# A change to a kernel

A Trainium2 kernel in Tile. Each change is traced through the code before it is run; then its result is given, and at the end why.

## The inputs

From the reference program:

~~~python
kernel_name = 'mk_gnn_ffn_d1_gnn_r8_1ae234'
~~~

The reference program's inputs, by name, type and shape:

~~~text
x: float32 [6250, 512]
src: int32 [100000]
dst: int32 [100000]
edge_attr_8: float32 [100000, 8]
L0_gnn_Wq: float32 [512, 512]
L0_gnn_bq: float32 [512]
L0_gnn_Wk: float32 [512, 512]
L0_gnn_bk: float32 [512]
L0_gnn_Wv: float32 [512, 512]
L0_gnn_bv: float32 [512]
L0_gnn_Wo: float32 [512, 512]
L0_gnn_bo: float32 [512]
L0_ffn_Wa: float32 [3, 160, 160]
L0_ffn_ba: float32 [3, 160]
L0_ffn_Ws: float32 [3, 160, 160]
L0_ffn_bs: float32 [3, 160]
~~~

## The kernel

This version passes the check below. Parts that the changes do not touch are left out, as marked.

~~~python
import math
from contextlib import ExitStack
import concourse.bass as bass
import concourse.tile as tile
from concourse import mybir
from concourse.ap import dram_disjoint_views
from concourse._compat import with_exitstack
F32 = mybir.dt.float32
I32 = mybir.dt.int32
AF = mybir.ActivationFunctionType
OP = mybir.AluOpType
AX = mybir.AxisListType
ET = mybir.EngineType
PSUM = bass.MemoryType.PSUM
DRAM = bass.MemoryType.DRAM
P = 128
# ... lines 17 to 19 left out
LOB = 17
OFF = 2048
LOM = (1 << LOB) - 1
ROW = 9
GB = 4
TK = 256
LA = 6
CAP = [34] + [25, 24, 23, 22, 21, 21, 20, 20, 20, 19, 19, 19] + [18] * 5 + [17] * 4 + [16] * 5 \
    + [15] * 5 + [14] * 4 + [13] * 4 + [12] * 3 + [11] * 3 + [10, 9, 8]
PART = 12
CG = 16
# ... lines 31 to 34 left out
):
    nc = tc.nc
    N, D = x.shape
    E = src.shape[0]
    H = edge_attr.shape[1]
    DK = D // H
    KC = D // P
    GE = Wa.shape[1]
    assert D == 512 and H == 8 and GE == 160
    NB = -(-N // P)
    NP = NB * P
    CE = -(-E // P)
    REM = E - (P - 1) * CE
    LO = 1024
# ... lines 49 to 52 left out
    LASTR = N - (NB - 1) * P
    const = ctx.enter_context(tc.tile_pool(name="const", bufs=1))
    dram = ctx.enter_context(tc.tile_pool(name="dram", bufs=1, space=DRAM))
    def ctile(shape, name, dt=F32, pool=const):
        return pool.tile(shape, dt, tag=name, name=name)
    iota_i = ctile([P, P], "iota_i", I32)
    nc.gpsimd.iota(iota_i, pattern=[[1, P]], base=0, channel_multiplier=0)
    part_i = ctile([P, 1], "part_i", I32)
    nc.gpsimd.iota(part_i, pattern=[[0, 1]], base=0, channel_multiplier=1)
    iota = ctile([P, P], "iota")
    nc.vector.tensor_copy(iota, iota_i)
    part = ctile([P, 1], "part")
    nc.vector.tensor_copy(part, part_i)
    ident = ctile([P, P], "ident")
    nc.vector.tensor_scalar(ident, iota, part, None, op0=OP.is_equal)
# ... lines 68 to 70 left out
    xx_d = ctile([NP, 2 * D], "xx_d", pool=dram)
# ... lines 72 to 77 left out
    nid = ctile([P, NB], "nid", I32)
# ... lines 79 to 81 left out
    def gather(dst_t, table, idx):
        nc.gpsimd.indirect_dma_start(
            out=dst_t, out_offset=None, in_=table,
            in_offset=bass.IndirectOffsetOnAxis(ap=idx, axis=0))
# ... lines 86 to 108 left out
    nc.gpsimd.iota(wgt_i, pattern=[[0, 4], [-1, 16]], base=16, channel_multiplier=0)
# ... lines 110 to 121 left out
    def sort_all(bufs, nh, nl, sgn, alt, psum, tick):
# ... lines 123 to 136 left out
        for d in range(1, nh.bit_length()):
            for j0 in range(0, nj, 4):
                j1 = min(j0 + 4, nj)
                pt = psum.tile([P, 4 * P], F32, tag="st", name="st")
# ... lines 141 to 143 left out
                nc.vector.tensor_tensor(
                    hv[1 - cur][:, j0 * nh:j1 * nh].rearrange("p (j h) -> p j h", h=nh),
                    pt[:, :(j1 - j0) * nh].rearrange("p (j h) -> p j h", h=nh),
                    sgn[:, d - 1, None, :nh].to_broadcast([P, j1 - j0, nh]), op=OP.mult)
# ... lines 148 to 153 left out
            for j0 in range(0, nj, 4):
                j1 = min(j0 + 4, nj)
                pt = psum.tile([P, 4 * P], F32, tag="st", name="st")
                for j in range(j0, j1):
                    nc.tensor.transpose(pt[:nh, (j - j0) * P:(j - j0 + 1) * P],
                                        hv[cur][:, j * nh:(j + 1) * nh], ident)
                nc.vector.tensor_copy(lv[1 - cur][:, j0 * P:j1 * P], pt[:nh, :(j1 - j0) * P])
# ... lines 161 to 165 left out
                tick()
        return lv[cur]
    with tc.tile_pool(name="sort", bufs=1, side="right") as sp, \
            tc.tile_pool(name="node", bufs=1, side="right") as wp, \
# ... lines 170 to 192 stand in the diff
        alt = ctile([P, 1], "alt", pool=sp)
        nc.vector.tensor_scalar(alt, alt_i, -2.0, 1.0, op0=OP.mult, op1=OP.add)
        gray = ctile([P, P], "gray", I32, pool=sp)
        nc.vector.tensor_scalar(gray, iota_i, 1, None, op0=OP.logical_shift_right)
        nc.vector.tensor_tensor(gray, gray, iota_i, op=OP.bitwise_xor)
        sgn = ctile([P, 7, P], "sgn", pool=sp)
        bit = ctile([P, 7, P], "bit", I32, pool=sp)
# ... lines 200 to 202 left out
        nc.vector.tensor_scalar(sgn, bit, -2.0, 1.0, op0=OP.mult, op1=OP.add)
        SG = 7
        NG = -(-NB // SG)
        xts = {}
        mean, rstd, shft = [ctile([P, NG * SG], nm, pool=wp) for nm in ("mean", "rstd", "shft")]
        if NB * P > N:
            nc.gpsimd.memset(rstd, 1.0)
            nc.gpsimd.memset(mean, 0.0)
        def nrows(b):
            return min(P, N - b * P)
        def load_x(b):
            xts[b] = np2.tile([P, D], F32, tag="xt", name="xt", bufs=3 * SG)
            nc.sync.dma_start(xts[b][:nrows(b)], x[b * P:b * P + nrows(b)])
        for b in range(SG):
            load_x(b)
# ... lines 218 to 234 stand in the diff
            g0, g1 = g * SG, min(g * SG + SG, NB)
            nc.scalar.activation(rstd[:, g0:g1], rstd[:, g0:g1], AF.Sqrt, bias=eps, scale=1.0 / D)
        def group_rstd(g):
            g0, g1 = g * SG, min(g * SG + SG, NB)
            nc.vector.reciprocal(rstd[:, g0:g1], rstd[:, g0:g1])
            nc.vector.tensor_tensor(shft[:, g0:g1], mean[:, g0:g1], rstd[:, g0:g1], op=OP.mult)
# ... lines 241 to 247 stand in the diff
        def turn(b, xn):
            r = nrows(b)
            pt = nps.tile([P, KC, P], F32, tag="tr", name="tr")
            for c in range(KC):
                nc.tensor.transpose(pt[:, c, :r], xn[:r, c * P:(c + 1) * P], ident[:r, :r])
            xnT = np2.tile([P, KC, P], F32, tag="xnT", name="xnT", bufs=3)
            nc.scalar.copy(xnT[:, :, :r], pt[:, :, :r])
            return xnT
        def node_work():
            xn, xnT = {}, {}
            group_rstd(0)
            for b in range(3):
                xn[b] = norm(b)
            xnT[0] = turn(0, xn.pop(0))
            yield
            seen = SG
            loaded = 2 * SG
            for b in range(NB):
                r = nrows(b)
# ... lines 267 to 273 stand in the diff
                        nc.tensor.matmul(pm[:r], xnT[b][:, c, :r], wkv[nm_][:, c, :],
                                         start=(c == 0), stop=(i == 1 and c == KC - 1))
                        if c < KC - 1 or i == 0:
                            yield
                    if i == 0:
                        nc.tensor.matmul(pm[:r], row1[:, :r], bkr, start=False, stop=True)
                        yield
                    nc.scalar.copy(kvt[:r, i * D:(i + 1) * D], pm[:r])
                nc.sync.dma_start(kv_d[b * P:b * P + r], kvt[:r])
                del xnT[b]
                if b + 3 < NB:
                    xn[b + 3] = norm(b + 3)
                for _ in range(3 if seen < b + 2 * SG else 1):
                    if seen < NB:
                        stats(seen)
                        if seen % SG == SG - 1 or seen == NB - 1:
                            group_sd(seen // SG)
# ... lines 291 to 293 left out
                            loaded += 1
                if b == 3:
                    group_rstd(1)
                elif (b + 6) % SG == 0 and 2 <= (b + 6) // SG < NG:
# ... lines 298 to 310 stand in the diff
                nc.gpsimd.memset(dt_, 0)
            nc.sync.dma_start(bt[:P - 1, :c1 - c0], full[:, c0:c1])
            nc.sync.dma_start(dt_[:P - 1, :c1 - c0], dfull[:, c0:c1])
            if last:
                r0 = (P - 1) * CE + c0
                nc.sync.dma_start(bt[P - 1:, :last], edge_attr[r0:r0 + last].rearrange(
                    "(p c) h -> p c h", p=1))
                nc.sync.dma_start(dt_[P - 1:, :last], dst[r0:r0 + last].rearrange(
# ... lines 319 to 325 stand in the diff
        def other_work():
            zr = ctile([P, 2 * D], "zr", pool=wp)
            nc.gpsimd.memset(zr, 0.0)
            if N < NP:
                nc.sync.dma_start(xx_d[N:], zr[:NP - N])
            nc.sync.dma_start(rec_d[0:1, :], zr[0:1, :ROW])
            yield
            chunks = list(range(0, CE, CB))
            cur = load_edges(chunks[0])
            for i in range(6):
# ... lines 336 to 354 stand in the diff
            nc.sync.dma_start(bvt, on_all(bv, 0, D))
            nc.sync.dma_start(bqr, bq.rearrange("(o n) -> o n", o=1))
            nc.sync.dma_start(bor, bo.rearrange("(o n) -> o n", o=1))
            wns = [load_step(s, w) for s, w in enumerate((Wa, Ws))]
            for s, (w, b_) in enumerate(((Wa, ba), (Ws, bs))):
                for p_ in range(2):
                    c = 2 * s + p_
                    cl = slice(c * R2, (c + 1) * R2)
                    with nc.allow_non_contiguous_dma(reason="a few columns of small matrices"):
                        for f0, col in ((0, 0), (2, 35)):
                            fr = slice(4 * p_ + f0, 4 * p_ + f0 + 2)
# ... lines 366 to 371 left out
                        nc.sync.dma_start(w2[cl, NC4, 2 * c:2 * c + 2], wc[P:])
                        for l, bt in ((0, b0), (1, b1)):
                            bc = b_[l].rearrange("(p n) -> p n", n=1)
                            nc.sync.dma_start(bt[:, c:c + 1], bc[:P])
# ... lines 376 to 382 stand in the diff
                for ic, (i0, ni) in enumerate(((0, P), (P, R2))):
                    nc.tensor.transpose(pt[ic][:ni, :P], wn[:, 0, i0:i0 + ni], ident)
                    nc.tensor.transpose(pt[ic][:ni, P:GE], wn[:R2, 1, i0:i0 + ni], ident[:R2, :R2])
                nc.scalar.copy(w1mm[s], pt[0][:, :P])
                for p_ in range(2):
                    c = 2 * s + p_
                    cl = slice(c * R2, (c + 1) * R2)
                    nc.scalar.copy(w1ml[c][:, cl], pt[0][:, P:GE])
                    nc.scalar.copy(w1lm[c][cl, :], pt[1][:R2, :P])
                    nc.scalar.copy(w1ll[cl, cl], pt[1][:R2, P:GE])
                yield
        for b in range(SG):
            stats(b)
        group_sd(0)
        nodes, others = node_work(), other_work()
        count = [0]
        def tick(units=1.2, other=True):
            count[0] += 1
            if count[0] > 12:
                a, b = int((count[0] - 1) * units), int(count[0] * units)
                for _ in range(b - a):
                    next(nodes, None)
            if other and count[0] % 3 == 0:
# ... lines 406 to 411 stand in the diff
        nc.vector.tensor_copy(F0, F0i)
        dg = ctile([P, P], "dg", pool=sp)
        nc.vector.tensor_scalar(dg, ident, F0, None, op0=OP.mult)
        ones = ctile([P, P], "ones", pool=sp)
        nc.gpsimd.memset(ones, 1.0)
        pF = sps.tile([P, 4 * P], F32, tag="st", name="pF")
        nc.tensor.matmul(pF[:, :P], ones, dg, start=True, stop=True)
        Fr = ctile([P, P], "Fr", pool=sp)
        nc.vector.tensor_copy(Fr, pF[:, :P])
        nn_i = ctile([P, NB], "nn_i", I32, pool=sp)
        nc.gpsimd.iota(nn_i, pattern=[[P, NB]], base=OFF, channel_multiplier=1)
        nn = ctile([P, NB], "nn", pool=sp)
        nc.vector.tensor_copy(nn, nn_i)
        skey = ctile([P, NB], "skey", I32, pool=sp)
        nc.vector.tensor_scalar(skey, nn_i, LOB, None, op0=OP.logical_shift_left)
# ... lines 427 to 433 stand in the diff
        nc.vector.tensor_scalar(rowf, rowf, -1.0, 0.0, op0=OP.add, op1=OP.max)
        row_i = ctile([P, NB], "row_i", I32, pool=sp)
        nc.vector.tensor_copy(row_i, rowf)
# ... lines 437 to 443 stand in the diff
            tick(1.3)
        Pn = ctile([P, 64], "Pn", pool=sp)
        nc.gpsimd.memset(Pn, float(E + NP))
        nc.vector.scalar_tensor_tensor(Pn[:, :NB], rowf, float(LO), cnt, op0=OP.mult, op1=OP.add)
        pP = sps.tile([P, 4 * P], F32, tag="st", name="pP")
        nc.tensor.transpose(pP[:64, :P], Pn, ident)
        nc.tensor.transpose(pP[:NB, P:P + 1], Pn[0:1, 1:NB + 1], ident[0:1, 0:1])
        PT = ctile([64, P + 1], "PT", pool=sp)
        nc.vector.tensor_copy(PT[:, :P], pP[:64, :P])
        nc.vector.tensor_copy(PT[:NB, P:], pP[:NB, P:P + 1])
        dgT = ctile([64, P], "dgT", pool=sp)
        nc.vector.tensor_tensor(dgT[:NB], PT[:NB, 1:], PT[:NB, :P], op=OP.subtract)
        nc.vector.tensor_scalar(dgT[:NB], dgT[:NB], -1.0, None, op0=OP.add)
        dgT_i = ctile([64, P], "dgT_i", I32, pool=sp)
        nc.vector.tensor_copy(dgT_i[:NB], dgT[:NB])
        nc.sync.dma_start(deg_d.rearrange("(b p) -> b p", p=P), dgT_i[:NB])
        k2 = [ctile([P, P], f"k2{i}", pool=sp) for i in range(2)]
        nc.vector.memset(k2[0], float(64 * (LOM + 1)))
        nc.vector.tensor_scalar(dgT[:NB], dgT[:NB], 63.0, -1.0, op0=OP.min, op1=OP.mult)
        nc.vector.tensor_scalar(dgT[:NB], dgT[:NB], 63.0, float(LOM + 1), op0=OP.add, op1=OP.mult)
        nc.vector.tensor_tensor(k2[0][:NB], dgT[:NB], PT[:NB, :P], op=OP.add)
        srt2 = sort_all(k2, 64, P, sgn, alt, sps, lambda: tick(0.3))
        pT = sps.tile([P, 4 * P], F32, tag="st", name="pT")
        nc.tensor.transpose(pT[:, :64], srt2, ident[:64, :64])
        pk_i = ctile([P, 64], "pk_i", I32, pool=sp)
# ... lines 469 to 471 left out
        cap = ctile([1, NB], "cap", pool=sp)
        for c in sorted(set(CAP)):
            bl = [b for b in range(NB) if CAP[b] == c]
            nc.gpsimd.memset(cap[:, bl[0]:bl[-1] + 1], float(c))
        dm_i = ctile([1, NB], "dm_i", I32, pool=sp)
        nc.vector.tensor_scalar(dm_i, pk_i[0:1, :NB], LOB, None, op0=OP.logical_shift_right)
        dm = ctile([1, NB], "dm", pool=sp)
        nc.vector.tensor_scalar(dm, dm_i, -1.0, 63.0, op0=OP.mult, op1=OP.add)
        ov = ctile([1, 1], "ov", pool=sp)
# ... lines 481 to 492 stand in the diff
        kgi = kg.bitcast(I32)
        fl = ap_.tile([P, first + C], I32, tag="fl" + t, name="fl", bufs=min(nbuf, 2))
        nc.vector.tensor_scalar(fl, kgi, LOB, None, op0=OP.logical_shift_right)
        if ids is not None:
            nc.vector.tensor_copy(f0, fl[:, 0:1])
            nc.vector.tensor_scalar(ids, fl[:, 0:1], float(-OFF), None, op0=OP.add)
        neg = ap_.tile([P, C], F32, tag="neg" + t, name="neg", bufs=nbuf)
        nc.vector.tensor_scalar(neg, fl[:, first:], f0, NEG, op0=OP.not_equal, op1=OP.mult)
        eid = ap_.tile([P, C], I32, tag="eid" + t, name="eid", bufs=nbuf)
        nc.vector.tensor_scalar(eid, kgi[:, first:], LOM, None, op0=OP.bitwise_and)
        return neg, eid
    def softmax(lg, rec, neg, m0, den0):
        n = lg.shape[1]
        nc.vector.scalar_tensor_tensor(lg, lg, SCALE, rec[:, :, 1:], op0=OP.mult, op1=OP.add)
        nc.vector.tensor_tensor(lg, lg, neg[:, :, None].to_broadcast([P, n, H]), op=OP.add)
        m = ap_.tile([P, H], F32, tag="m", name="m", bufs=3)
        nc.vector.tensor_reduce(m, lg.rearrange("p c h -> p h c"), AX.X, OP.max)
        if m0 is None:
# ... lines 511 to 513 left out
        nc.vector.tensor_tensor(lg, lg, m[:, None, :].to_broadcast([P, n, H]), op=OP.subtract)
        nc.scalar.activation(lg, lg, AF.Exp)
        den = ap_.tile([P, H], F32, tag="den", name="den", bufs=3)
        nc.vector.tensor_reduce(den, lg.rearrange("p c h -> p h c"), AX.X, OP.add)
        cor = None
        if m0 is not None:
            cor = ap_.tile([P, H], F32, tag="cor", name="cor")
            nc.vector.tensor_tensor(cor, m0, m, op=OP.subtract)
            nc.scalar.activation(cor, cor, AF.Exp)
            nc.vector.tensor_tensor(den0, den0, cor, op=OP.mult)
            nc.vector.tensor_tensor(den, den, den0, op=OP.add)
        return m, den, cor
    def heads(t):
        return t.rearrange("p (h d) -> p h d", h=H)
    def add_to(y, p_y, cor):
        nc.vector.tensor_tensor(y, y, cor[:, :, None].to_broadcast([P, H, DK]), op=OP.mult)
        nc.vector.tensor_tensor(y, y, heads(p_y), op=OP.add)
    def divide(y, sums, den):
        some = ap_.tile([P, 1], F32, tag="some", name="some")
        nc.vector.tensor_scalar(some, den[:, 0:1], 0.5, None, op0=OP.is_gt)
        nc.vector.tensor_scalar(den, den, 0.5, None, op0=OP.max)
        nc.vector.reciprocal(den, den)
        nc.vector.tensor_tensor(
            y, sums, den[:, :, None].to_broadcast([P, H, DK]), op=OP.mult)
        nc.vector.scalar_tensor_tensor(y, heads(bvt), some, y, op0=OP.mult, op1=OP.add)
    def scatter(dst_t, src_t, idx, rows):
# ... lines 540 to 558 stand in the diff
        nc.vector.tensor_reduce(
            dot[:, s:s + n, :], k.rearrange("p s (h d) -> p s h d", h=H), AX.X, OP.add)
    def weigh(kvt, n, p, s, on_act):
        v = kvt[:, :n, D:].rearrange("p s (h d) -> p s h d", h=H)
        if on_act:
            for i in range(n):
                for h in range(H):
                    nc.scalar.mul(v[:, i, h], v[:, i, h], p[:, s + i, h:h + 1])
# ... lines 567 to 590 stand in the diff
                                       op0=OP.mult, op1=OP.mult)
        s1 = o2.tile([P, GB], F32, tag="s1", name="s1", bufs=2)
        nc.vector.tensor_scalar(s1[:, :n], sd[:, :n], 1.0, None, op0=OP.add)
        xn = o2.tile([P, GB, P], F32, tag="xn", name="xn")
# ... lines 595 to 603 stand in the diff
            op0=OP.is_gt, op1=OP.mult)
        nm = o2.tile([P, GB, 4], F32, tag="nm", name="nm")
        nc.vector.tensor_reduce(
            nm[:, :n], sc[:, :n].rearrange("p j (q k) -> p j q k", q=4), AX.X, OP.max)
        nz = o2.tile([P, GB, 4], F32, tag="nz", name="nz")
        nc.vector.tensor_scalar(nz[:, :n], nm[:, :n], 0.0, None, op0=OP.is_gt)
        nc.vector.tensor_scalar(nm[:, :n], nm[:, :n], -1.0, 16.0, op0=OP.mult, op1=OP.add)
        ft = o2.tile([P, GB, 2, 4], F32, tag="ft", name="ft")
        nc.vector.tensor_tensor(
            ft[:, :n, :, 0:2], nm[:, :n].rearrange("p j (f a) -> p j a f", f=2),
# ... lines 614 to 626 stand in the diff
            h1 = o2.tile([P, NC4 + 1, TK], F32, tag="h1", name="h1")
            for c in range(NC4 + 1):
                pm = ops.tile([P, D], F32, tag="mm", name="pm3")
                nc.tensor.matmul(pm[:, :nt], w0[:, c * P:(c + 1) * P], fT[:, t0:t1],
# ... lines 631 to 636 stand in the diff
                    terms = [(w1mm[c // 2], c), (w1lm[c], NC4)]
                else:
                    terms = [(w1ml[k], k) for k in range(NC4)] + [(w1ll, NC4)]
                pm = ops.tile([P, D], F32, tag="mm", name="pm4")
                for i, (w, k) in enumerate(terms):
                    nc.tensor.matmul(pm[:, :nt], w, h1[:, k, :nt],
# ... lines 643 to 657 stand in the diff
        nc.vector.tensor_tensor(
            md[:, :n], fl[:, :n, 1:3], fl[:, :n, 0:1].to_broadcast([P, n, 2]), op=OP.mult)
        na = o2.tile([P, GB], F32, tag="na", name="na")
        nc.vector.tensor_scalar(na[:, :n], fl[:, :n, 1], -1.0, 1.0, op0=OP.mult, op1=OP.add)
        nc.vector.tensor_tensor(md[:, :n, 1], md[:, :n, 1], na[:, :n], op=OP.mult)
        ac = o2.tile([P, GB], F32, tag="ac", name="ac")
        nc.vector.tensor_tensor(ac[:, :n], md[:, :n, 0], md[:, :n, 1], op=OP.add)
        ys = o2.tile([P, GB, 2, 4], F32, tag="ys", name="ys")
        nc.vector.tensor_tensor(
            ys[:, :n].rearrange("p j s k -> p j (s k)"),
            py[:, :n].rearrange("p j s k -> p j (s k)"),
            b2.rearrange("p c k -> p (c k)")[:, None, :].to_broadcast([P, n, 8]), op=OP.add)
        nc.vector.tensor_tensor(
            ys[:, :n], ys[:, :n], md[:, :n, :, None].to_broadcast([P, n, 2, 4]), op=OP.mult)
        yr = o2.tile([P, GB, 2, 2], F32, tag="yr", name="yr")
        nc.vector.tensor_tensor(
            yr[:, :n].rearrange("p j a k -> p j (a k)"), ys[:, :n, 0], ys[:, :n, 1], op=OP.add)
        de = o2.tile([P, GB, 33], F32, tag="de", name="de")
        nc.vector.scalar_tensor_tensor(
            de[:, :n, 32], yr[:, :n, 1, 1], 0.5, ac[:, :n], op0=OP.is_gt, op1=OP.mult)
        dg = o2.tile([P, GB, 2], F32, tag="dg", name="dg")
        nc.vector.tensor_scalar(
            dg[:, :n], yr[:, :n, :, 0], 0.0, 15.0, op0=OP.max, op1=OP.min)
        nc.vector.tensor_scalar(dg[:, :n], dg[:, :n], 8388608.0, None, op0=OP.add)
        nc.vector.tensor_scalar(dg[:, :n], dg[:, :n], -8388608.0, None, op0=OP.add)
        d16 = de[:, :n, :32].rearrange("p j (a k) -> p j a k", a=2)
        nc.vector.tensor_tensor(
            d16, iota[:, None, None, :16].to_broadcast([P, n, 2, 16]),
            dg[:, :n, :, None].to_broadcast([P, n, 2, 16]), op=OP.is_equal)
        nc.vector.scalar_tensor_tensor(
            de[:, :n, :32], de[:, :n, :32], 2.0, ac[:, :n, None].to_broadcast([P, n, 32]),
            op0=OP.mult, op1=OP.mult)
        nc.vector.tensor_tensor(
            x1[:, :n, 128:161], x1[:, :n, 128:161], de[:, :n], op=OP.add)
    views = dram_disjoint_views(out, NB)
    st = {}
    def fetch_keys(b):
        C = CAP[b]
# ... lines 696 to 742 stand in the diff
                    n = min(2, s1 - s)
                    kvt = kvp.tile([P, 2, 2 * D], F32, tag="kv", name="kv")
                    for k in range(n):
                        gather(kvt[:, k, :], kv_d, rec[:, s + k, 0:1].bitcast(I32))
# ... lines 747 to 787 stand in the diff
    def general(b, rows):
        pc = o2.tile([P, 1], I32, tag="g_pc", name="pc")
        with nc.allow_non_contiguous_dma(reason="a column of a small table"):
            nc.sync.dma_start(pc, pos_d.rearrange("(b p) -> p b", p=P)[:, b])
        k0 = o2.tile([P, 1], F32, tag="g_k0", name="k0")
        gather(k0, words, pc)
        f_i = o2.tile([P, 1], I32, tag="g_f", name="f_i")
        nc.vector.tensor_scalar(f_i, k0.bitcast(I32), LOB, None, op0=OP.logical_shift_right)
        f0 = o2.tile([P, 1], F32, tag="g_f0", name="f0")
        nc.vector.tensor_copy(f0, f_i)
        ids = o2.tile([P, 1], I32, tag="g_id", name="ids")
        nc.vector.tensor_scalar(ids, f_i, float(-OFF), None, op0=OP.add)
        dg_i = o2.tile([P, 1], I32, tag="g_dg", name="dg_i")
        gather(dg_i, deg_d.rearrange("(m n) -> m n", n=1), ids)
# ... lines 802 to 804 left out
        nc.tensor.transpose(pt[0:1, :P], dg_f, ident)
        nr = o2.tile([1, 1], F32, tag="g_nr", name="nr")
        nc.vector.tensor_reduce(nr, pt[0:1, :P], AX.X, OP.max)
# ... lines 808 to 816 stand in the diff
        nc.vector.memset(m, FLOOR)
        den = o2.tile([P, H], F32, tag="g_d", name="den")
        nc.vector.memset(den, 0.0)
        rounds = nc.values_load(
            nr_i[0:1, 0:1], min_val=1, max_val=-(-E // CG),
            skip_runtime_bounds_check_because="no node has more edges than there are")
        with tc.For_i(0, rounds, 1):
            nc.vector.tensor_scalar(pc, pc, 1.0, float(NK - CG), op0=OP.add, op1=OP.min)
            kg = ap_.tile([P, CG], F32, tag="kg", name="kgg", bufs=2)
            gather(kg, words, pc)
            nc.vector.tensor_scalar(pc, pc, float(CG - 1), None, op0=OP.add)
            neg, eid = decode(kg, 0, CG, f0, "", LA + 2)
            rec = ap_.tile([P, CG, ROW], F32, tag="rec", name="recg", bufs=LA + 2)
            for s in range(CG):
                gather(rec[:, s, :], rec_d, eid[:, s:s + 1])
            dot = ap_.tile([P, CG, H], F32, tag="dot", name="dotg", bufs=2)
            kvs = []
            for s in range(0, CG, 2):
                kvt = kvp.tile([P, 2, 2 * D], F32, tag="kv", name="kvg")
                for i in range(2):
                    gather(kvt[:, i, :], kv_d, rec[:, s + i, 0:1].bitcast(I32))
                kvs.append((kvt, 2, s))
                dots(kvt, 2, q, dot, s)
            mx, dx, cor = softmax(dot, rec, neg, m, den)
            nc.vector.tensor_copy(m, mx)
            nc.vector.tensor_copy(den, dx)
            p_y = ops.tile([P, D], F32, tag="p_y", name="p_yg")
            for kvt, n, s in kvs:
                weigh(kvt, n, dot, s, False)
                for j in range(n):
                    nc.tensor.matmul(p_y, ident, kvt[:, j, D:], start=(s + j == 0),
                                     stop=(s + j == CG - 1))
# ... lines 849 to 857 stand in the diff
        general(slice(NB - 1, NB), LASTR)
_INS = ['x', 'src', 'dst', 'edge_attr_8', 'L0_gnn_Wq', 'L0_gnn_bq', 'L0_gnn_Wk', 'L0_gnn_bk', 'L0_gnn_Wv',
        'L0_gnn_bv', 'L0_gnn_Wo', 'L0_gnn_bo', 'L0_ffn_Wa', 'L0_ffn_ba', 'L0_ffn_Ws', 'L0_ffn_bs']
def kernel(**inputs):
# ... lines 862 to 868 left out
    for name in _INS:
        a = _np.ascontiguousarray(inputs[name])
        arrays[f"in_{name}_dram"] = a
        args.append(nc.dram_tensor(f"in_{name}_dram", a.shape, _mybir.dt.from_np(a.dtype), kind="ExternalInput").ap())
    shape = inputs["x"].shape
    args.append(nc.dram_tensor("out_0_dram", shape, _mybir.dt.float32, kind="ExternalOutput").ap())
# ... lines 875 to 878 left out
~~~

## The check

Each version is built for the chip and then run in the instruction-level simulator with its race detector on. The run must end, and the outputs must be finite and agree with the reference within bounds. A version can fail by a data race, a semaphore race, a deadlock, NaN or inf, wrong values, a read of memory that it has not written, or a refusal by the build. The simulator fills memory that was never written with NaN and refuses most reads of bytes that still belong to an earlier tile. Tile gives a tile its slot at its first write; tiles of one tag take their slots in the order in which the code first writes them, while other ready work may be reordered; a deadlock over slots is found when the kernel is built.

## Change 1, to the kernel above

~~~diff
--- before.py
+++ after.py
@@ -170,23 +170,29 @@
             tc.tile_pool(name="node2", bufs=2, side="right") as np2, \
             tc.tile_pool(name="sps", bufs=2, space=PSUM) as sps, \
             tc.tile_pool(name="nps", bufs=2, space=PSUM) as nps, \
-            tc.manual_schedule(engines={ET.PE, ET.Activation, ET.DVE, ET.Pool}):
+            ExitStack() as ctx2, \
+            tc.manual_schedule(engines={ET.PE, ET.Activation, ET.DVE, ET.Pool, ET.SP}):
         key = [ctile([P, LO], f"key{i}", pool=sp) for i in range(2)]
         ki = key[0].bitcast(I32)
         src_i = ctile([P, LO], "src_i", I32, pool=sp)
         nc.sync.dma_start(src_i[:P - 1, :CE], src[:(P - 1) * CE].rearrange("(p c) -> p c", c=CE))
-        nc.sync.dma_start(src_i[P - 1:, :REM], src[(P - 1) * CE:].rearrange("(p c) -> p c", p=1))
-        if REM < CE:
-            pad = ctile([1, CE - REM], "pad", I32, pool=sp)
-            nc.gpsimd.memset(pad, NP)
-            nc.scalar.dma_start(src_i[P - 1:, REM:CE], pad)
+        nc.sync.dma_start(src_i[P - 1:, :CE], src[E - CE:].rearrange("(p c) -> p c", p=1))
         nc.gpsimd.iota(src_i[:, CE:CE + NB], pattern=[[P, NB]], base=0, channel_multiplier=1)
         nc.gpsimd.memset(src_i[:, CE + NB:], NP)
         num_i = ctile([P, CE], "num_i", I32, pool=sp)
         nc.gpsimd.iota(num_i, pattern=[[1, CE]], base=1, channel_multiplier=CE)
-        nc.vector.tensor_scalar(src_i, src_i, float(OFF), None, op0=OP.add)
-        nc.vector.tensor_scalar(ki[:, CE:], src_i[:, CE:], LOB, None, op0=OP.logical_shift_left)
-        nc.vector.tensor_scalar(ki[:, :CE], src_i[:, :CE], LOB, None, op0=OP.logical_shift_left)
+        col_i = ctile([P, CE], "col_i", I32, pool=sp)
+        nc.gpsimd.iota(col_i, pattern=[[1, CE]], base=0, channel_multiplier=0)
+        twice = ctile([P, 1], "twice", pool=sp)
+        nc.vector.tensor_scalar(twice, part, float(P - 1), float(CE - REM), op0=OP.is_equal,
+                                op1=OP.mult)
+        nc.vector.tensor_scalar(num_i, num_i, twice, None, op0=OP.subtract)
+        nc.vector.tensor_scalar(col_i, col_i, twice, float(NP + OFF), op0=OP.is_lt, op1=OP.mult)
+        nc.vector.tensor_scalar(ki[:, CE:], src_i[:, CE:], float(OFF), None, op0=OP.add)
+        nc.vector.tensor_scalar(ki[:, CE:], ki[:, CE:], LOB, None, op0=OP.logical_shift_left)
+        nc.vector.scalar_tensor_tensor(ki[:, :CE], src_i[:, :CE], float(OFF), col_i,
+                                       op0=OP.add, op1=OP.max)
+        nc.vector.tensor_scalar(ki[:, :CE], ki[:, :CE], LOB, None, op0=OP.logical_shift_left)
         nc.vector.tensor_tensor(ki[:, :CE], ki[:, :CE], num_i, op=OP.bitwise_or)
         alt_i = ctile([P, 1], "alt_i", I32, pool=sp)
         nc.vector.tensor_scalar(alt_i, part_i, 1, None, op0=OP.bitwise_and)
@@ -218,17 +224,17 @@
         wkv = {}
         for nm, w in (("k", Wk), ("v", Wv)):
             wkv[nm] = ctile([P, KC, D], "w" + nm, pool=wp)
-            nc.scalar.dma_start(wkv[nm], w.rearrange("(c p) n -> p c n", p=P))
+            nc.sync.dma_start(wkv[nm], w.rearrange("(c p) n -> p c n", p=P))
         bkr = ctile([1, D], "bkr", pool=wp)
-        nc.scalar.dma_start(bkr, bk.rearrange("(o n) -> o n", o=1))
+        nc.sync.dma_start(bkr, bk.rearrange("(o n) -> o n", o=1))
         for b in range(SG, 2 * SG):
             load_x(b)
         def stats(b):
             r = nrows(b)
-            jk = np2.tile([P, D], F32, tag="jk", name="jk", bufs=2)
+            jk = np2.tile([P, D], F32, tag="jk", name="jk", bufs=1)
             nc.scalar.activation(jk[:r], xts[b][:r], AF.Copy, scale=-1.0 / D,
                                  accum_out=mean[:r, b:b + 1])
-            jk = np2.tile([P, D], F32, tag="jk", name="jk", bufs=2)
+            jk = np2.tile([P, D], F32, tag="jk", name="jk", bufs=1)
             nc.scalar.activation(jk[:r], xts[b][:r], AF.Square, bias=mean[:r, b:b + 1], scale=1.0,
                                  accum_out=rstd[:r, b:b + 1])
         def group_sd(g):
@@ -241,7 +247,9 @@
         def norm(b):
             r = nrows(b)
             xn = np2.tile([P, D], F32, tag="xn", name="xn", bufs=4)
-            nc.scalar.activation(xn[:r], xts.pop(b)[:r], AF.Identity, bias=shft[:r, b:b + 1],
+            xt = xts.pop(b)
+            nc.sync.dma_start(xx_d[b * P:b * P + r, :D], xt[:r])
+            nc.scalar.activation(xn[:r], xt[:r], AF.Identity, bias=shft[:r, b:b + 1],
                                  scale=rstd[:r, b:b + 1])
             nc.sync.dma_start(xx_d[b * P:b * P + r, D:], xn[:r])
             return xn
@@ -267,7 +275,7 @@
                 if b + 1 < NB:
                     xnT[b + 1] = turn(b + 1, xn.pop(b + 1))
                     yield
-                kvt = np2.tile([P, 2 * D], F32, tag="kvt", name="kvt", bufs=4)
+                kvt = np2.tile([P, 2 * D], F32, tag="kvt", name="kvt", bufs=3)
                 for i, nm_ in enumerate("kv"):
                     pm = nps.tile([P, D], F32, tag="mm", name="pm", bufs=4)
                     for c in range(KC):
@@ -298,13 +306,15 @@
                     group_rstd((b + 6) // SG)
                 yield
         CB = 196
+        eg_cm = tc.tile_pool(name="edge", bufs=2, side="right")
+        eg = eg_cm.__enter__()
         full = edge_attr[:(P - 1) * CE].rearrange("(p c) h -> p c h", c=CE)
         rec_v = rec_d[1:].rearrange("(p c) k -> p c k", p=P)
         dfull = dst[:(P - 1) * CE].rearrange("(p c) -> p c", c=CE)
         def load_edges(c0):
             c1 = min(c0 + CB, CE)
-            bt = np2.tile([P, CB, H], F32, tag="bt", name="bt")
-            dt_ = np2.tile([P, CB], I32, tag="dt", name="dt")
+            bt = eg.tile([P, CB, H], F32, tag="bt", name="bt")
+            dt_ = eg.tile([P, CB], I32, tag="dt", name="dt")
             last = max(min(c1, REM) - c0, 0)
             if last < c1 - c0:
                 nc.gpsimd.memset(bt, 0.0)
@@ -319,7 +329,7 @@
                     "(p c) -> p c", p=1))
             return bt, dt_, c0, c1
         def load_step(s, w):
-            wn = np2.tile([P, 2, GE], F32, tag="wn", name="wn")
+            wn = eg.tile([P, 2, GE], F32, tag="wn", name="wn")
             nc.sync.dma_start(wn[:, 0, :], w[1, :P, :])
             nc.sync.dma_start(wn[:R2, 1, :], w[1, P:, :])
             return wn
@@ -336,19 +346,14 @@
                 yield
             for i in range(len(chunks)):
                 nxt = load_edges(chunks[i + 1]) if i + 1 < len(chunks) else None
-                for _ in range(4):
+                for _ in range(6):
                     yield
                 bt, dt_, c0, c1 = cur
-                R = np2.tile([P, CB, ROW], F32, tag="R", name="R", bufs=1)
+                R = eg.tile([P, CB, ROW], F32, tag="R", name="R")
                 nc.scalar.copy(R[:, :c1 - c0, 1:], bt[:, :c1 - c0])
                 nc.gpsimd.tensor_copy(R.bitcast(I32)[:, :c1 - c0, 0], dt_[:, :c1 - c0])
                 nc.sync.dma_start(rec_v[:, c0:c1], R[:, :c1 - c0])
                 cur = nxt
-                yield
-            for r0 in range(0, N, 8 * P):
-                r1 = min(r0 + 8 * P, N)
-                nc.sync.dma_start(xx_d[r0:r1, :D], x[r0:r1])
-                yield
                 yield
             nc.sync.dma_start(wq, Wq.rearrange("(c p) n -> p c n", p=P))
             nc.sync.dma_start(wo, Wo.rearrange("(c p) n -> p c n", p=P))
@@ -376,7 +381,7 @@
                             nc.sync.dma_start(bt[cl, NC4:], bc[P:])
                         nc.sync.dma_start(b2[:, c, :], on_all(b_, 2 * GE + 100, 2))
                     yield
-            for _ in range(4):
+            for _ in range(6):
                 yield
             for s, wn in enumerate(wns):
                 pt = [nps.tile([P, D], F32, tag="tr", name="ptw") for _ in range(2)]
@@ -406,6 +411,10 @@
                 next(others, None)
         srt = sort_all(key, P, LO, sgn, alt, sps, tick)
         nc.sync.dma_start(sorted_d.rearrange("(p c) -> p c", c=LO), srt)
+        for _ in others:
+            pass
+        eg_cm.__exit__(None, None, None)
+        gp = ctx2.enter_context(tc.tile_pool(name="gr", bufs=7, side="right"))
         F0i = ctile([P, 1], "F0i", I32, pool=sp)
         nc.vector.tensor_scalar(F0i, srt.bitcast(I32)[:, 0:1], LOB, None, op0=OP.logical_shift_right)
         F0 = ctile([P, 1], "F0", pool=sp)
@@ -427,7 +436,7 @@
         rowf = ctile([P, NB], "rowf", pool=sp)
         for c0 in range(0, NB, SG):
             n = min(SG, NB - c0)
-            cmp = np2.tile([P, SG, P], F32, tag="gr", name="cmp", bufs=5)
+            cmp = gp.tile([P, SG, P], F32, tag="gr", name="cmp")
             nc.vector.tensor_tensor(cmp[:, :n], Fr[:, None, :].to_broadcast([P, n, P]),
                                     nn[:, c0:c0 + n, None].to_broadcast([P, n, P]), op=OP.is_lt)
             nc.vector.tensor_reduce(rowf[:, c0:c0 + n], cmp[:, :n], AX.X, OP.add)
@@ -437,7 +446,7 @@
         cnt = ctile([P, NB], "cnt", pool=sp)
         srows = sorted_d.rearrange("(p c) -> p c", c=LO)
         for b in range(NB):
-            gr = np2.tile([P, LO], F32, tag="gr", name="gr", bufs=5)
+            gr = gp.tile([P, LO], F32, tag="gr", name="gr")
             gather(gr, srows, row_i[:, b:b + 1])
             nc.vector.tensor_scalar(gr, gr, skey.bitcast(F32)[:, b:b + 1], None, op0=OP.is_lt,
                                     op1=OP.add, accum_out=cnt[:, b:b + 1])
@@ -481,12 +490,11 @@
         nc.vector.tensor_tensor(dm, dm, cap, op=OP.is_gt)
         nc.vector.tensor_reduce(ov, dm, AX.X, OP.max)
         nc.vector.tensor_copy(over_i, ov)
-        for it in (nodes, others):
-            for _ in it:
-                pass
+        for _ in nodes:
+            pass
     main = dict(reuse_waits="tile")
     ap_ = ctx.enter_context(tc.tile_pool(name="ap", bufs=2, **main))
-    kvp = ctx.enter_context(tc.tile_pool(name="kvp", bufs=12, **main))
+    kvp = ctx.enter_context(tc.tile_pool(name="kvp", bufs=11, **main))
     o2 = ctx.enter_context(tc.tile_pool(name="o2", bufs=1, **main))
     ops = ctx.enter_context(tc.tile_pool(name="ops", bufs=2, space=PSUM, **main))
     def decode(kg, first, C, f0, t, nbuf, ids=None):
@@ -540,19 +548,18 @@
         nc.gpsimd.indirect_dma_start(
             out=dst_t, out_offset=bass.IndirectOffsetOnAxis(ap=idx[:rows], axis=0),
             in_=src_t[:rows], in_offset=None)
-    def project(xg):
+    def project(xg, q):
         pt = ops.tile([P, KC, P], F32, tag="tr", name="tr")
         for c in range(KC):
             nc.tensor.transpose(pt[:, c, :], xg[:, D + c * P:D + (c + 1) * P], ident)
         xT = o2.tile([P, KC, P], F32, tag="xT", name="xT", bufs=2)
         nc.scalar.copy(xT, pt)
+        yield
         pm = ops.tile([P, D], F32, tag="mm", name="pmq")
         for c in range(KC):
             nc.tensor.matmul(pm, xT[:, c, :], wq[:, c, :], start=(c == 0), stop=False)
         nc.tensor.matmul(pm, row1, bqr, start=False, stop=True)
-        q = o2.tile([P, D], F32, tag="q", name="q", bufs=2)
         nc.scalar.copy(q, pm)
-        return q
     def dots(kvt, n, q, dot, s):
         k = kvt[:, :n, :D]
         nc.vector.tensor_tensor(k, k, q[:, None, :].to_broadcast([P, n, D]), op=OP.mult)
@@ -567,24 +574,28 @@
         else:
             nc.vector.tensor_tensor(
                 v, v, p[:, s:s + n, :, None].to_broadcast([P, n, H, DK]), op=OP.mult)
-    def attend_out(y, x1, mv):
+    def attend_out(y, xg, x1, mv):
         pt = ops.tile([P, KC, P], F32, tag="tr", name="tr")
         yf = y.rearrange("p h d -> p (h d)")
         for c in range(KC):
             nc.tensor.transpose(pt[:, c, :], yf[:, c * P:(c + 1) * P], ident)
         yT = o2.tile([P, KC, P], F32, tag="xT", name="yT", bufs=2)
         nc.scalar.copy(yT, pt)
+        yield
         pm = ops.tile([P, D], F32, tag="mm", name="pm2")
         for c in range(KC):
             nc.tensor.matmul(pm, yT[:, c, :], wo[:, c, :], start=(c == 0), stop=False)
         nc.tensor.matmul(pm, row1, bor, start=False, stop=True)
-        nc.vector.tensor_tensor(x1, pm, x1, op=OP.add)
+        yield
+        yield
+        nc.vector.tensor_tensor(x1, pm, xg[:, :D], op=OP.add)
         st = o2.tile([P, 6], F32, tag="st", name="st", bufs=2)
         nc.vector.bn_stats(st, x1)
         nc.vector.bn_aggr(mv, st)
     def alu(x1, mv, n):
         sd = o2.tile([P, GB], F32, tag="sd", name="sd", bufs=2)
         nc.scalar.activation(sd[:, :n], mv[:, :n, 1], AF.Sqrt, bias=eps, scale=1.0)
+        yield
         nc.vector.reciprocal(sd[:, :n], sd[:, :n])
         nb_ = o2.tile([P, GB], F32, tag="nb", name="nb", bufs=2)
         nc.vector.scalar_tensor_tensor(nb_[:, :n], mv[:, :n, 0], -1.0, sd[:, :n],
@@ -595,9 +606,10 @@
         for j in range(n):
             nc.vector.tensor_scalar(
                 xn[:, j], x1[:, j, :P], mv[:, j, 0:1], sd[:, j:j + 1], op0=OP.subtract, op1=OP.mult)
-            nc.scalar.activation(x1[:, j, :D], x1[:, j, :D], AF.Identity, bias=nb_[:, j:j + 1],
+            nc.scalar.activation(x1[:, j], x1[:, j], AF.Identity, bias=nb_[:, j:j + 1],
                                  scale=s1[:, j:j + 1])
         ntok = n * P
+        yield
         sc = o2.tile([P, GB, 4 * 16], F32, tag="sc", name="sc")
         nc.vector.scalar_tensor_tensor(
             sc[:, :n], xn[:, :n, 16:80], 0.5, wgt[:, None, :].to_broadcast([P, n, 64]),
@@ -614,13 +626,16 @@
             nz[:, :n].rearrange("p j (f a) -> p j a f", f=2), op=OP.mult)
         nc.vector.tensor_copy(
             ft[:, :n, :, 2:4], xn[:, :n, None, 105:107].to_broadcast([P, n, 2, 2]))
+        yield
         pf = ops.tile([P, D], F32, tag="tr", name="pf")
         for j in range(n):
             nc.tensor.transpose(
                 pf[:8, j * P:(j + 1) * P], ft[:, j].rearrange("p a f -> p (a f)"), ident)
+        yield
         fT = o2.tile([8, GB * P], F32, tag="fT", name="fT")
         nc.vector.tensor_copy(fT[:, :ntok], pf[:8, :ntok])
         yf = o2.tile([8, GB * P], F32, tag="yf", name="yf")
+        yield
         for t0 in range(0, ntok, TK):
             t1 = min(t0 + TK, ntok)
             nt = t1 - t0
@@ -631,6 +646,7 @@
                                  start=True, stop=True)
                 nc.scalar.activation(h1[:, c, :nt], pm[:, :nt], AF.Relu,
                                      bias=b0[:, c:c + 1], scale=1.0)
+            yield
             h2 = o2.tile([P, NC4 + 1, TK], F32, tag="h2", name="h2")
             for c in range(NC4 + 1):
                 if c < NC4:
@@ -643,15 +659,20 @@
                                      start=(i == 0), stop=(i == len(terms) - 1))
                 nc.scalar.activation(h2[:, c, :nt], pm[:, :nt], AF.Relu,
                                      bias=b1[:, c:c + 1], scale=1.0)
+                if c % 2:
+                    yield
+            yield
             p3 = ops.tile([8, D], F32, tag="p3", name="p3", bufs=1)
             for c in range(NC4 + 1):
                 nc.tensor.matmul(p3[:, :nt], w2[:, c, :], h2[:, c, :nt],
                                  start=(c == 0), stop=(c == NC4))
+            yield
             nc.vector.tensor_copy(yf[:, t0:t1], p3[:, :nt])
         py = ops.tile([P, GB, 2, 4], F32, tag="py", name="py", bufs=1)
         for j in range(n):
             nc.tensor.transpose(py[:, j].rearrange("p s k -> p (s k)"),
                                 yf[:, j * P:(j + 1) * P], ident[:8, :8])
+        yield
         fl = o2.tile([P, GB, 3], F32, tag="fl2", name="fl")
         nc.vector.tensor_scalar(fl[:, :n], xn[:, :n, 0:3], 0.5, None, op0=OP.is_gt)
         md = o2.tile([P, GB, 2], F32, tag="md", name="md")
@@ -696,47 +717,95 @@
         t, nbuf = ("0", 1) if b == 0 else ("", LA + 2)
         kg = ap_.tile([P, C + 1], F32, tag="kg" + t, name="kg", bufs=min(nbuf, 2))
         gather(kg, words, pos_i[:, b:b + 1])
+        st[b] = dict(kg=kg)
+    def read_keys(b):
+        C = CAP[b]
+        t, nbuf = ("0", 1) if b == 0 else ("", LA + 2)
         f0 = ap_.tile([P, 1], F32, tag="f0", name="f0")
-        neg, eid = decode(kg, 1, C, f0, t, nbuf, ids=nid[:, b:b + 1])
+        neg, eid = decode(st[b]["kg"], 1, C, f0, t, nbuf, ids=nid[:, b:b + 1])
         rec = ap_.tile([P, C, ROW], F32, tag="rec" + t, name="rec", bufs=nbuf)
-        st[b] = dict(neg=neg, rec=rec, eid=eid, left=list(range(C)))
+        st[b].update(neg=neg, rec=rec, eid=eid, left=list(range(C)))
     def fetch_rec(b, n):
         s_ = st[b]
         for s in s_["left"][:n]:
             gather(s_["rec"][:, s, :], rec_d, s_["eid"][:, s:s + 1])
         s_["left"] = s_["left"][n:]
+    def fetch_nodes(b):
+        xg = ap_.tile([P, 2 * D], F32, tag="xg", name="xg", bufs=4)
+        gather(xg, xx_d, nid[:, b:b + 1])
+        st[b].update(xg=xg, q=o2.tile([P, D], F32, tag="q", name="q", bufs=3))
+    going = []
     groups = {}
-    def fetch_nodes(b):
+    def pump():
+        for g in list(going):
+            if next(g, True):
+                going.remove(g)
+    def run(g):
+        for _ in g:
+            pass
+        if g in going:
+            going.remove(g)
+    def group_end(g, n):
+        x1, mv, _ = groups[g]
+        for _ in alu(x1, mv, n):
+            yield
+        yield
+        yield
+        for j in range(n):
+            scatter(views[g + j], x1[:, j], nid[:, g + j:g + j + 1],
+                    LASTR if g + j == NB - 1 else P)
+    def start_group(g):
+        if g - 2 * GB in groups:
+            run(groups.pop(g - 2 * GB)[2])
+        groups[g] = [o2.tile([P, GB, D], F32, tag="x1", name="x1", bufs=2),
+                     o2.tile([P, GB, 2], F32, tag="mv", name="mv", bufs=2), None]
+    def part_end(b, i, parts, p_y, cor, den):
+        for _ in range(3):
+            yield
+        s_ = st[b]
+        if i:
+            y = s_["y"]
+            add_to(y, p_y, cor)
+        else:
+            y = s_["y"] = o2.tile([P, H, DK], F32, tag="y", name="y", bufs=2)
+            if parts > 1:
+                nc.vector.tensor_copy(y, heads(p_y))
+        if i < parts - 1:
+            return
+        divide(y, y if i else heads(p_y), den)
+        yield
         g = b - b % GB
-        if g not in groups:
-            groups[g] = (o2.tile([P, GB, 2 * D], F32, tag="x1", name="x1", bufs=2),
-                         o2.tile([P, GB, 2], F32, tag="mv", name="mv", bufs=2))
-        gather(groups[g][0][:, b - g], xx_d, nid[:, b:b + 1])
-    later = []
-    with tc.manual_schedule(engines={ET.Pool}):
+        if g == b:
+            start_group(g)
+        x1, mv, _ = groups[g]
+        for _ in attend_out(y, s_["xg"], x1[:, b - g], mv[:, b - g]):
+            yield
+        del st[b]
+        if b - g == GB - 1 or b == NB - 1:
+            groups[g][2] = group_end(g, b - g + 1)
+            going.append(groups[g][2])
+    with tc.manual_schedule(engines={ET.PE, ET.Activation, ET.DVE, ET.Pool}):
         for b in range(LA + 1):
             fetch_keys(b)
+            read_keys(b)
             if b:
                 fetch_rec(b - 1, P)
         for b in range(2):
             fetch_nodes(b)
+        run(project(st[0]["xg"], st[0]["q"]))
         for b in range(NB):
             C = CAP[b]
             s_ = st[b]
-            rec = s_["rec"]
-            x1, mv = groups[b - b % GB]
-            j0 = b % GB
-            if b + LA + 1 < NB:
-                fetch_keys(b + LA + 1)
+            rec, q = s_["rec"], s_["q"]
             ahead = b + LA if b + LA < NB else None
-            while later and later[0][0] <= b:
-                later.pop(0)[1]()
-            q = project(x1[:, j0])
             parts = -(-C // PART)
-            m = den = y = None
+            m = den = None
             for i in range(parts):
                 s0, s1 = C * i // parts, C * (i + 1) // parts
                 n_ = s1 - s0
+                if i == parts - 1 and b + 1 < NB:
+                    pj = project(st[b + 1]["xg"], st[b + 1]["q"])
+                    going.append(pj)
                 dot = ap_.tile([P, n_, H], F32, tag="dot", name="dot", bufs=2)
                 kvs = []
                 for s in range(s0, s1, 2):
@@ -747,41 +816,29 @@
                     kvs.append((kvt, n, s - s0))
                     if ahead is not None:
                         fetch_rec(ahead, 2)
+                    if s == s0 and i == 0:
+                        if b + LA + 1 < NB:
+                            fetch_keys(b + LA + 1)
+                        if b + 2 < NB:
+                            fetch_nodes(b + 2)
+                    pump()
                     dots(kvt, n, q, dot, s - s0)
-                if i == parts - 1:
-                    if ahead is not None:
-                        fetch_rec(ahead, P)
-                    if b + 2 < NB:
-                        fetch_nodes(b + 2)
+                    if s == s0 + 2 and i == parts - 1 and b + LA + 1 < NB:
+                        read_keys(b + LA + 1)
+                if i == parts - 1 and ahead is not None:
+                    fetch_rec(ahead, P)
                 m, den, cor = softmax(dot, rec[:, s0:s1], s_["neg"][:, s0:s1], m, den)
                 p_y = ops.tile([P, D], F32, tag="p_y", name="p_y")
                 for k, (kvt, n, s) in enumerate(kvs):
-                    weigh(kvt, n, dot, s, (k * 3) % 5 >= 2)
+                    weigh(kvt, n, dot, s, k % 2 == 1)
                     for j in range(n):
                         nc.tensor.matmul(p_y, ident, kvt[:, j, D:], start=(s + j == 0),
                                          stop=(s + j == n_ - 1))
-                if i:
-                    add_to(y, p_y, cor)
-                    if i == parts - 1:
-                        divide(y, y, den)
-                else:
-                    y = o2.tile([P, H, DK], F32, tag="y", name="y", bufs=2)
-                    if parts == 1:
-                        divide(y, heads(p_y), den)
-                    else:
-                        nc.scalar.copy(y, heads(p_y))
-            attend_out(y, x1[:, j0, :D], mv[:, j0])
-            if j0 == GB - 1 or b == NB - 1:
-                alu(x1, mv, j0 + 1)
-                def store(x1=x1, b=b, j0=j0):
-                    for j in range(j0 + 1):
-                        blk = b - j0 + j
-                        scatter(views[blk], x1[:, j, :D], nid[:, blk:blk + 1],
-                                LASTR if blk == NB - 1 else P)
-                later.append((b + 3, store))
-            del st[b]
-        for _, f in later:
-            f()
+                going.append(part_end(b, i, parts, p_y, cor, den))
+            if b + 1 < NB:
+                run(pj)
+        while going:
+            pump()
     with nc.allow_non_contiguous_dma(reason="columns of a small table"):
         over = nc.values_load(over_i[0:1, 0:1], min_val=0, max_val=1,
                               skip_runtime_bounds_check_because="it is the result of a comparison")
@@ -808,9 +865,10 @@
         nr_i = o2.tile([1, 1], I32, tag="g_ni", name="nr_i")
         nc.vector.tensor_scalar(nr_i, nr, 1.0, float(CG - 1), op0=OP.max, op1=OP.add)
         nc.vector.tensor_scalar(nr_i, nr_i, CG.bit_length() - 1, None, op0=OP.logical_shift_right)
-        x1 = o2.tile([P, GB, 2 * D], F32, tag="x1", name="x1", bufs=2)
-        gather(x1[:, 0], xx_d, ids)
-        q = project(x1[:, 0])
+        xg = ap_.tile([P, 2 * D], F32, tag="xg", name="xgg", bufs=4)
+        gather(xg, xx_d, ids)
+        q = o2.tile([P, D], F32, tag="q", name="qg", bufs=3)
+        run(project(xg, q))
         y = o2.tile([P, H, DK], F32, tag="y", name="y", bufs=2)
         nc.vector.memset(y, 0.0)
         m = o2.tile([P, H], F32, tag="g_m", name="m")
@@ -849,9 +907,10 @@
             add_to(y, p_y, cor)
         divide(y, y, den)
         mv = o2.tile([P, GB, 2], F32, tag="mv", name="mv", bufs=2)
-        attend_out(y, x1[:, 0, :D], mv[:, 0])
-        alu(x1, mv, 1)
-        scatter(out, x1[:, 0, :D], ids, rows)
+        x1 = o2.tile([P, GB, D], F32, tag="x1", name="x1", bufs=2)
+        run(attend_out(y, xg, x1[:, 0], mv[:, 0]))
+        run(alu(x1, mv, 1))
+        scatter(out, x1[:, 0], ids, rows)
     with tc.If(over > 0):
         with tc.For_i(0, NB - 1, 1) as b:
             general(bass.ds(b, 1), P)
~~~

### Trace

1. Hunks in order, no judgement:
- Sort set-up: SP joins the manual schedule. The last src row is read from `src[E - CE:]`. New `col_i` and `twice`; `num_i` and `ki` are formed differently.
- Weights and `bkr` load on SP; `jk` has 1 buffer.
- `norm` also stores `xt` to `xx_d[:, :D]`; `kvt` has 3 buffers.
- New pool `eg` (tags bt, dt, wn, R); the DRAM copy x to `xx_d` is removed; yield counts change.
- `others` is drained after the sort, `eg` is closed, `gp` opens with 7 slots.
- `nodes` alone is drained at the end; `kvp` goes to 11.
- `project`, `attend_out` and `alu` become generators; `x1` shrinks to D columns; `xg` (4 buffers) is new, and `q` goes to 3.
- The main loop runs with PE, Activation, DVE and Pool in code order. `pump`, `run`, `group_end`, `start_group` and `part_end` appear.
- `general` uses `xg`, `q` and `run`.

2. Sizes. `for c in sorted(set(CAP))` takes `bl[0]` for every value, 8 included, which stands only at index 48, and `CAP[b]` must exist. CAP counts 1+12-entry list+5+4+5+5+4+4+3+3+3 = 49, so NB = 49.

3. Are the duplicated edges in row 127 masked? `twice` is CE-REM there and 0 elsewhere. `num_i` becomes 1+127*CE+c-(CE-REM), and since E = 127*CE+REM that is (E-CE+c)+1, the right edge number. Columns below CE-REM get NP+OFF by the `max`, the pad key; the others get 0, below src+2048. All values are below 2^24, within the fp32 arithmetic the Trainium skill states for VectorE ("DVE Perf Modes"). Shifts act on raw bits. Closed.

4. Does `xx_d` still get its left half? `nc.sync.dma_start(xx_d[b * P:b * P + r, :D], xt[:r])` runs for b = 0..48, and `for _ in nodes: pass` completes it. Rows from N come from `zr`. Closed.

5. `jk` is written by two ACT instructions in order and never read. `eg` holds two each of 6272, 784, 7056 and 1280 bytes, about 31 KB; `gp` 28 KB. They replace about 44 KB in `np2`, with `kvt` and `jk` down 6 KB. `eg` closes only after `for _ in others: pass`, so its last user `wn` has been emitted. In the main part: `xg` +16 KB, `q` +2 KB, `x1` -16 KB, `kvp` -8 KB. Space falls.

6. Keys: at block b the first pair emits `fetch_keys(b + LA + 1)`, and the pair at s0+2 of the last part emits `read_keys`. Every part has at least 6 edges, so s0+2 exists. `fetch_rec` for that block starts at b+1. `neg` and `rec` need b..b+7, 8 slots, and LA+2 = 8. Closed.

7. Can `xg` with 4 slots hang Pool? `fetch_nodes(b + 2)` needs xg(b-2) freed by `nc.vector.tensor_tensor(x1, pm, xg[:, :D], op=OP.add)`. `part_end` nexts: 1-3 plain yields, 4 divide, 5 transposes, 6 matmuls, 7 the second of the two yields, 8 the add. These count one per `pump`, one per kv pair. The add must enter DVE's order before `dots` of pair 2 in block b, since the pair-2 gathers stand behind `fetch_nodes` on Pool. Pumps available: pairs of b-1 plus 2. The last such b is 46, and block 45 has CAP 11, 6 pairs: 6+2 = 8. CAP 13 splits into 6 and 7: 3+4 pairs. It holds, exactly at the limit.

8. PSUM: `p_y` has 2 buffers; part k is read at next 4, and parts k+1 and k+2 give at least 7 pumps before p_y(k+2) is written. `pm2` is held for two pumps in one of the two "mm" slots; slots come from a free pool, so `pm3` can use the other one. Closed.

9. Which tiles live across yields in `alu`? `xn = o2.tile([P, GB, P], F32, tag="xn", name="xn")` gives no bufs, and `o2` is opened with bufs=1, so there is one slot. It is first written by DVE `tensor_scalar(xn[:, j], ...)` and last read by `nc.vector.tensor_scalar(fl[:, :n], xn[:, :n, 0:3], ...)`, after `py`. Previously `alu` ran whole. Can two groups' `alu` now be interleaved?

10. Nexts of a full `alu` (n = 4, ntok = 512, TK = 256, two trips): 1 Sqrt; 2 `xn` written; 3 features; 4 `pf`; 5 `fT`; 6 `h1`; 7 and 8 at c = 1 and 3; 9 after c = 4; 10 `p3`; 11 copy and second `h1`; 12, 13, 14; 15 `p3`; 16 `py`; 17 `fl` reads `xn`. So `xn` is held from next 2 to next 17.

11. A middle pair of groups, 40 and 44: their ends are four blocks apart, blocks 44..47 with 6+6... and corrected by CAP: block 44 has 11, 45 has 11, 46 has 10, 47 has 9, so pairs 6, 6, 5, 5 = 22 pumps as an order of size. With the 8-next delay equal on both, the lag is the pumps of iterations 44 to 47 for `part_end` of 43 against 47, 22 in all. 22 exceeds 15, so `xn` is free in time.

12. The last groups: 48 % 4 = 0, so group 48 has only block 48, while group 44 ends at block 47. `part_end(47)` is appended after block 47. Block 48 has CAP 8, one part, 4 pairs, so 4 pumps; then `part_end(48)` is appended and only `while going: pump()` remains. Number the tail pumps: at pump 4 `part_end(47)` makes its 8th next and appends `group_end(44)`, whose next 1 is pump 5. At pump 8 `part_end(48)` ends and appends `group_end(48)`, whose next 1 is pump 9.

13. Thus `alu` of 48 writes `xn` at tail pump 10. Then `alu` of 44 is at next 6, and its `fl` read of `xn` comes at pump 21. Does something finish group 44 first? `start_group(48)` tests `g - 2 * GB in groups`, g = 40, and runs that one only. Nothing else calls `run` on 44 there.

14. Can DVE reorder to escape? `tc.manual_schedule(engines={ET.PE, ET.Activation, ET.DVE, ET.Pool})` keeps DVE in code order. The write of xn(48) needs the only slot, which is released after the `fl` read of xn(44), and that read stands behind it on the same DVE order. Neither can go. A release never comes, whatever the timings. `sd`, `nb` and `s1` have two buffers, but `xn` does not.

15. `general`: `xg` uses the same tag and shape, `run` exhausts each generator, and `x1[:, 0]` has D columns as `scatter` needs. No further fault shows there.

16. Weighing: the sort changes and space close; the `xg` ring is tight but holds. The single `xn` slot, wanted by group 48 eleven pumps before group 44 finishes reading, blocks on every schedule. The forecast is a slot deadlock, found when the kernel is built.

Verdict before the run: it deadlocks (chance of passing: 6 in 100).

### Result

The version deadlocked.

~~~text
DeadlockException: Deadlock detected!
Tile xn_19066 (needed by I-19067, InstTensorScalarPtr from kernel.py::607) is waiting for a slot of tag 'xn' (without tag= or offset=, a tile's tag is its name) of pool 'o2' (bufs=1); all of that tag's slots are held by xn_19012.
Tile pm4_19088 (needed by I-19089, InstMatmult from kernel.py::658) is waiting for a slot of tag 'mm' of pool 'ops' (bufs=2); all of that tag's slots are held by pm4_19070, pm4_19074.
If the tiles on a line above must be live at the same time, raise bufs= for their tag or give some of them another tag.
  line 934, in kernel: with _tile.TileContext(nc) as tc:
~~~

## Trying a fix

Steps 12 to 14 found this: `xn_19066` is group 48's, `xn_19012`, holding the one slot, is group 44's. The `pm4` line follows from it: ACT's `x1` activation waits for the blocked read of `x1`. `group_end` must wait while its predecessor is in `going`.

~~~diff
--- before.py
+++ after.py
@@ -748,4 +748,6 @@
     def group_end(g, n):
         x1, mv, _ = groups[g]
+        while g - GB in groups and groups[g - GB][2] in going:
+            yield
         for _ in alu(x1, mv, n):
             yield
~~~

Group 44 has 19 nexts, so group 48 starts `alu` only at tail pump 23, after 44's last read of `xn` and its scatters are emitted. Groups 40 and 44 lie 22 pumps apart, so the wait stays idle there. `start_group` has already popped the predecessor of any group it runs, so `run` cannot spin. No tile grows. The remaining risk is a race or wrong value that the build failure hid, in the sort set-up or the new generators. Chance of passing: 84 in 100.

The patched version passed the check.

The run confirms the cure for the check; the patched version was not run on a chip. It gives up the overlap of group 48's end with group 44's, and waits slightly past the last read of `xn`, until the scatters. A second slot for `xn` alone would not do: `fT` and `yf` have one slot too and would collide in the same tail. Only this tail needs the wait, since earlier groups lie further apart.

## Why change 1 failed

The rule is this: a tile gets its slot at its first write, and a one-slot tag gives it again only after the last use of the tile that holds it. Under `tc.manual_schedule` with `ET.DVE`, where that last use and the next tile's first write are both on DVE, that last use must therefore come first in code order. Before the change `alu` was a plain function that ran whole, so two groups' uses of `xn` could not interleave.

On a chip. The build stops while the instructions are being ordered, so no program exists and nothing reaches a chip.

The trace in hindsight. Steps 10, 12 and 13 decided it and hold, as does the recount in step 11, 6+6+5+5 = 22 against 15. The message's second line, on tag 'mm', was not foreseen. The patched version passes with the `xg` and `p_y` rings untouched, so the counts of steps 7 and 8 raised no fault in the check.

To carry over. When a function that ran whole becomes a generator stepped beside others under a manual schedule, compare each tile's span in steps with the shortest gap between its start and the start that needs its slot again, which is the next start where the tag has one slot, the last short group included.
